# A change to a kernel

A Trainium2 kernel in raw Bass. Each change is traced through the code before it is run; then its result is given, and at the end why.

## The inputs

From the reference program:

~~~python
kernel_name = 'mk_perceiver_d1_seqx_r2_4f2c6f'
~~~

The reference program's inputs, by name, type and shape:

~~~text
x: float32 [8, 128, 512]
ctx_768: float32 [8, 2048, 384]
mask_BxS2_bk0: bool [8, 2048]
L0_xattn_W_q: float32 [512, 512]
L0_xattn_W_k: float32 [384, 512]
L0_xattn_W_v: float32 [384, 512]
L0_xattn_W_o: float32 [512, 512]
L0_xattn_b_o: float32 [512]
L0_attn_Wq: float32 [512, 1024]
L0_attn_Wkv: float32 [512, 2048]
L0_attn_Wo: float32 [1024, 512]
L0_ffn_w_gate: float32 [2048, 512]
L0_ffn_w_up: float32 [2048, 512]
L0_ffn_w_down: float32 [512, 2048]
~~~

## The kernel

This version passes the check below. Parts that the changes do not touch are left out, as marked.

~~~python
from contextlib import ExitStack
import concourse.bass as bass
from concourse import mybir
ALU = mybir.AluOpType
ACT = mybir.ActivationFunctionType
F32 = mybir.dt.float32
F32R = mybir.dt.float32r
BF16 = mybir.dt.bfloat16
I32 = mybir.dt.int32
U8 = mybir.dt.uint8
AX_X = mybir.AxisListType.X
P = 128
# ... lines 13 to 15 left out
EPS = 1e-5
CLIP = 1e-5
START = 3
def kernel_body(nc, x, ctx_768, mask, xa_wq, xa_wk, xa_wv, xa_wo, xa_bo,
                                at_wq, at_wkv, at_wo, w_gate, w_up, w_down, out):
    B, N, D = x.shape
    S, CD = ctx_768.shape[1:]
    DK, CK = D // P, CD // P
    H, DH = xa_wq.shape[1] // 64, 64
# ... lines 25 to 27 left out
    F = w_gate.shape[0]
    FK, FC = F // P, F // 512
    CHUNK = 512
    NC = S // CHUNK
    CT = CHUNK // P
    G = N // 16
    PIECE = 1024
# ... lines 35 to 38 left out
    tern_dram = nc.dram_tensor("tern_dram", [G, P, 3 * PIECE], BF16, kind="Internal").ap()
    with ExitStack() as ctx:
        def sb(name, shape, dt=F32):
            return ctx.enter_context(nc.sbuf_tensor(name, shape, dt))
# ... lines 43 to 48 left out
        neg_half = sb("neg_half", [P, B])
        stats = sb("stats", [P, 2, 6])
        mv = sb("mv", [P, B, 2])
        var_eps = sb("var_eps", [P, B])
        rstd = sb("rstd", [P, B])
        chunk_any = sb("chunk_any", [B, NC])
        batch_any = sb("batch_any", [B, 1])
        weight4 = sb("weight4", [B, NC])
        code_f = sb("code_f", [B, NC])
        code_i = sb("code_i", [B, 1], I32)
        code_row = sb("code_row", [1, B], I32)
        weight16 = sb("weight16", [1, B])
        code_rf = sb("code_rf", [1, B])
        code_sum = sb("code_sum", [1, 2])
# ... lines 63 to 69 stand in the diff
        negm_old = sb("negm_old", [P, H])
        shift = sb("shift", [P, H])
        alpha = sb("alpha", [P, H])
        csum = sb("csum", [P, H])
        l_all = sb("l_all", [P, B, H])
# ... lines 75 to 81 left out
        wmean = sb("wmean", [P, 3])
        nmean = sb("nmean", [P, 3])
        wscale = sb("wscale", [P, 3])
        qs = sb("qs", [P, 2, 16])
        BASE = 25600
        assert nc.sbuf_base <= BASE, nc.sbuf_base
        def at(name, kib, *dims, dt=F32):
            return nc.alloc_sbuf_tensor_at(name, [P, *dims], dt, offset=BASE + 1024 * kib)
# ... lines 90 to 96 left out
        x_all = at("x_all", 0, B, D)
        ln_T = Split("ln_T", 16, DK, G * P)
        wk = Split("wk", 48, CK, D)
        wv = Split("wv", 60, CK, D)
        wo = Split("wo", 72, DK, D)
# ... lines 102 to 109 left out
        xo = at("xo", 158, D)
        xn_c = at("xn_c", 160, D)
        on_c = at("on_c", 162, D)
        o_all = at("o_all", 164, B, D)
        qT_all = at("qT_all", 180, DK, B * P)
        bo = at("bo", 196, D)
        wq = Split("wq", 164, DK, D)
# ... lines 117 to 119 left out
        wq_raw = at("wq_raw", 138, DK, D)
        wk_raw = at("wk_raw", 146, CK, D)
        wv_raw = at("wv_raw", 130, CK, D)
        wo_raw = at("wo_raw", 108, DK, D)
        mask_all = at("mask_all", 158, S, dt=U8)
        wv2_raw = at("wv2_raw", 180, DK, HD2)
        wv2 = Split("wv2", 88, DK, HD2)
# ... lines 127 to 137 left out
        wqk_raw = at("wqk_raw", 8, 2 * DK, P)
        wqk = Split("wqk", 80, 2 * DK, P)
        tern_raw = at("tern_raw", 172, 2, 3 * PIECE)
        w_T = at("w_T", 16, 2, DK, F, dt=BF16)
        wd_T = at("wd_T", 124, FK, D, dt=BF16)
        tstage = at("tstage", 140, 2, 3 * PIECE, dt=BF16)
        o_g = at("o_g", 152, 2, HD2)
        oT = Split("oT", 160, 2, HD2)
# ... lines 146 to 152 stand in the diff
        bank = [ctx.enter_context(nc.psum_tensor(f"bank{i}", [P, 512], F32)) for i in range(8)]
        bank_b = [b[:, :].bitcast(BF16) for b in bank]
# ... lines 155 to 157 left out
        def sems(engine, names):
            made = [ctx.enter_context(nc.semaphore(n)) for n in names.split()]
# ... lines 160 to 191 stand in the diff
        def own(eng, s, base, ins, n):
            ins.then_inc(s, 1)
            eng.wait_ge(s, START + base + n)
        def live_chunks(eng):
            eng.wait_ge(code_packed, START + 1)
            low_half = eng.value_load(code[0:1, 0:1], min_val=0, max_val=65535)
# ... lines 198 to 207 left out
        def f32(ap):
            return ap.bitcast(F32)
# ... lines 210 to 216 left out
        def rows(w):
            return w.rearrange("(k p) n -> p k n", p=P)
        def within(n):
            return n if isinstance(n, int) else n & (B - 1)
        def tile_of(t, n):
            return t[:, bass.ds(within(n), 1), :].rearrange("p a d -> p (a d)")
        def raw_piece(m, w):
            return tern_raw[:, bass.ds(m & 1, 1), w * PIECE:(w + 1) * PIECE].rearrange("p a n -> p (a n)")
        def heads(ap):
            return ap.rearrange("p (h o) -> p h o", o=1).broadcast_to([P, H, DH])
# ... lines 227 to 244 stand in the diff
            def load_chunk(first_key):
                first_word = first_key * CD
                if not isinstance(first_key, int):
                    first_key, first_word = sp.snap(first_key), sp.snap(first_word)
                all_turned, all_read = sp.snap(turned), sp.snap(read)
                sp.wait_ge(cxT_ps, all_turned)
                sp.wait_ge(bias_done, all_read)
                sp.dma_start(cx[:], ctx_v[:, bass.ds(first_word, CHUNK * CD)].rearrange(
                    "a (p t d) -> p (a t) d", p=P, d=CD)).then_inc(cx_in, 16)
                sp.dma_start(mask_row[:], mask_v[:, bass.ds(first_key, CHUNK)]).then_inc(mrow_in, 16)
            bits = live_chunks(sp)
            with sp.Fori(0, B) as b:
                live = next_batch(sp, bits)
                with sp.Fori(0, NC) as c:
                    with sp.If(((live >> c) & 1) != 0):
                        load_chunk((b * NC + c) * CHUNK)
# ... lines 261 to 267 stand in the diff
                sp.dma_start(x_mid_dram[bass.ds(b, 1)].rearrange("a p d -> p (a d)"), tile_of(x_all, b)).then_inc(x_mid_out, 16)
            sp.wait_ge(lnT_lo, START + B)
            sp.wait_ge(x_mid_out, 16 * B)
            for g in range(G):
                if g >= 2:
                    sp.wait_ge(absw_done, START + g - 1)
                to = absw[g % 2]
# ... lines 275 to 281 stand in the diff
                to, piece = tern_raw[:, bass.ds(slot, 1), :].rearrange("p a n -> p (a n)"), bass.ds(piece, 1)
                for w, (view, t) in enumerate(((gate_v, 2), (up_v, 2), (down_v, DK))):
                    sp.dma_start(to[:, w * PIECE:(w + 1) * PIECE].rearrange("p (t i) -> p t i", t=t),
                                 view[piece].rearrange("a p t i -> p (a t) i")).then_inc(traw_in, 16)
            def weights_ahead(m, more):
                column, mid, ahead, slot = sp.snap(m * P + P), sp.snap(m), sp.snap((m + 2) & (G - 1)), sp.snap(m & 1)
                all_weights = sp.snap(48 * (m + 2))
                sp.wait_ge(wqk_lo, START + m + 1)
                sp.dma_start(wqk_raw[:, 0:DK, :], wq2_v[:, :, bass.ds(column, P)]).then_inc(wqk_in, 16)
                sp.dma_start(wqk_raw[:, DK:2 * DK, :], wkv_v[:, :, bass.ds(column, P)]).then_inc(wqk_in, 16)
# ... lines 292 to 294 left out
                sp.dma_start(tern_dram[bass.ds(mid, 1)].rearrange("a p n -> p (a n)"), tern[:]).then_inc(tern_out, 16)
                if more:
# ... lines 297 to 303 stand in the diff
            load_weights(1, 1)
            with sp.Fori(0, PAIRS - 2) as m:
                weights_ahead(m, True)
            weights_ahead(PAIRS - 2, False)
            sp.wait_ge(tern_done, START + PAIRS)
# ... lines 309 to 322 stand in the diff
                sp.wait_ge(y_done, START + g + 1)
                for b in range(B):
                    sp.dma_start(out[b:b + 1, bass.ds(first, 16), :].rearrange("a q d -> q (a d)"),
                                 x_all[16 * b:16 * b + 16, bass.ds(tile, 1), :].rearrange("q a d -> q (a d)")).then_inc(y_out, 16)
            sp.wait_ge(y_out, 16 * B * G)
        @block.gpsimd
        def _(pool):
# ... lines 330 to 342 left out
            for m in (ident, ident_b):
                nc.gpsimd.affine_select(out=m[:], in_=m[:], compare_op=ALU.not_equal, fill=1.0, base=0,
                                        pattern=[[-1, P]], channel_multiplier=1).then_inc(consts, 1)
            v = onehot[:].rearrange("k (a q) -> k a q", q=16)
            nc.gpsimd.affine_select(out=v, in_=v, compare_op=ALU.not_equal, fill=1.0, base=0,
                                    pattern=[[0, P // 16], [-1, 16]], channel_multiplier=1).then_inc(consts, 1)
            v = block_mask[:].rearrange("k (a q) -> k a q", q=16)
            nc.gpsimd.affine_select(out=v, in_=v, compare_op=ALU.not_equal, fill=0.0, base=0,
                                    pattern=[[0, CHUNK // 16], [-1, 16]], channel_multiplier=1).then_inc(consts, 1)
            def rsqrt(b, var, done):
                pool.wait_ge(var, START + b + 1)
# ... lines 354 to 365 stand in the diff
                residual(b)
            rsqrt(B - 1, var_c, rstd_c)
            with pool.Fori(0, G) as g:
                rsqrt(g, var_f, rstd_f)
        @block.tensor
        def _(pe):
# ... lines 372 to 412 left out
                queries(B // 2 - 1, u)
# ... lines 414 to 421 stand in the diff
                pe.wait_ge(cx_in, 16 * n + 16)
                pe.wait_ge(v_dve, START + 2 * n)
                pe.wait_ge(v_act, START + 2 * n)
                for i in range(CK):
                    for t in range(CT):
# ... lines 427 to 446 left out
            def chunk(b, n):
                ahead = pe.snap(n + 1)
                def scores(h):
# ... lines 450 to 457 left out
                    to = bank[3 + h % 2][:]
# ... lines 459 to 533 left out
            with pe.Fori(0, B) as b:
# ... lines 535 to 540 left out
                with pe.If(b > 1):
                    turn_norm(b - 2)
                pe.wait_ge(o_done, START + chunks)
                with pe.If(b > 0):
                    project_output(b - 1)
                turn_output(b)
# ... lines 547 to 553 stand in the diff
                    pe.wait_ge(v2_act, START + 2 * t + u - 1)
                    pe.wait_ge(v2_dve, START + 2 * t + u - 1)
                    for half in range(2):
                        product(bank[2 * u + half][:], lambda k, w: part(lnT_g, w)[:, u, k * P:(k + 1) * P],
                                lambda k, w: part(wv2, w)[:, k, half * 512:half * 512 + 512], DK).then_inc(v2_ps, 1)
# ... lines 559 to 662 left out
            def up_gate(n, u):
                pe.wait_ge(xqT_done, START + n + 1)
                for c in range(FC):
                    for which, s, used in ((0, g_ps, sg_done), (1, u_ps, h_done)):
                        pe.wait_ge(used, START + FC * n + c - 1)
                        for k in range(DK):
                            last = mm(bank[3 + 2 * which + c % 2][:], xqT[:, u, k * P:(k + 1) * P],
                                      w_T[:, which, k, c * 512:c * 512 + 512], start=(k == 0), stop=(k == DK - 1))
                        last.then_inc(s, 1)
            def down(n):
                pe.wait_ge(hqT_done, START + 2 * n + 2)
                pe.wait_ge(y_done, START + n)
                for k in range(FK):
                    last = mm(bank[7][:], hqT[:, k * P:(k + 1) * P], wd_T[:, k, :], start=(k == 0), stop=(k == FK - 1))
                last.then_inc(y_ps, 1)
            turn_x(0, 0)
            up_gate(0, 0)
            turn_x(1, 1)
            up_gate(1, 1)
            with pe.Fori(1, G // 2) as t:
# ... lines 683 to 692 left out
        def _(act):
            start(act, "act")
            cp, fn = nc.scalar.copy, nc.scalar.activation
# ... lines 696 to 701 left out
            def q_copy(t, u):
                act.wait_ge(q_ps, START + 2 * t + u + 1)
                act.wait_ge(qT_ps, START + 2 * t + u - 1)
                cp(q_a[:, u, :], bank[2 + u][:]).then_inc(q_done, 1)
            x_high(0, 0)
            x_high(0, 1)
            with act.Fori(1, B // 2) as t:
                for u in range(2):
                    q_copy(t - 1, u)
# ... lines 711 to 723 stand in the diff
            def context_high(n):
                for i in range(CK):
                    act.wait_ge(cxT_ps, START + CK * n + i + 1)
                    cp(cxT.hi[:, i, :], bank[i][:]).then_inc(cxT_hi, 1)
            def key_high(n, g):
                act.wait_ge(kT_ps, START + DK * n + g + 1)
                cp(kT.hi[:, g, :], key_bank[g][:]).then_inc(kT_hi, 1)
# ... lines 731 to 733 left out
            def chunk(b, n):
                ahead = act.snap(n + 1)
# ... lines 736 to 771 left out
            def norm_high(b):
                act.wait_ge(lnT_ps, START + b + 1)
                to = ln_T.hi[:].rearrange("p k (g i q) -> p k g i q", i=B, q=16)[:, :, :, bass.ds(within(b), 1), :]
                cp(to.rearrange("p k g a q -> p k (g a) q"),
                   bank[6][:].rearrange("p (k g q) -> p k g q", k=DK, q=16)).then_inc(lnT_hi, 1)
            def projected(b):
                act.wait_ge(xo_ps, START + b + 1)
                act.wait_ge(x_mid, START + b)
                cp(xo[:], bank[7][:]).then_inc(xo_done, 1)
            def query_high(b, chunks):
                act.wait_ge(s_ps, START + H * chunks)
                cp(qT.hi[:], qT_all[:, :, bass.ds(within(b) * P, P)]).then_inc(qT_hi, 1)
# ... lines 784 to 790 left out
            with act.Fori(0, B) as b:
                live = next_batch(act, bits)
                with act.Fori(0, NC) as c:
# ... lines 794 to 808 stand in the diff
            act.wait_ge(lnT_hi, START + B)
            def group_copy(g, u):
                act.wait_ge(v2_ps, START + 2 * g - 2)
# ... lines 812 to 829 stand in the diff
                cp(qT2[:, half, :], bank[0][:]).then_inc(qT2_done, 1)
# ... lines 831 to 843 left out
            def ternary_round(m):
                for w in range(3):
                    act.wait_ge(tern_clipped, START + 3 * m + w + 1)
                    piece = raw_piece(m, w)
# ... lines 848 to 852 left out
            def pair(m, first):
# ... lines 854 to 862 left out
                if isinstance(m, int):
                    weights_high(m + 1)
                else:
                    with act.If(m < PAIRS - 1):
                        weights_high(m + 1)
                exp2(m, 1, 0)
# ... lines 869 to 875 stand in the diff
            prob_copy(PAIRS - 1, 1)
            act.wait_ge(o2_done, START + 2 * PAIRS)
            with act.Fori(0, G // 2) as t:
                for u in range(2):
                    n = 2 * t + u
                    act.wait_ge(oT_ps, START + 4 * t)
                    cp(o_g[:, u, :], o_tok[:, bass.ds(n, 1), :].rearrange("p a n -> p (a n)")).then_inc(og_done, 1)
# ... lines 883 to 892 left out
            def quantised_x(n, u):
                act.wait_ge(xr_done, START + n + 1)
                act.wait_ge(xqT_ps, START + n - 1)
                fn(xq[:, u, :], xn_f[:, u, :], ACT.Copy, bias=-ROUND).then_inc(xq_done, 1)
# ... lines 897 to 914 left out
            def mlp_tile(n, u, first, steady):
                x_copy(n, u)
                if steady:
                    h_copy(n - 2)
                silu(n, u, 0)
                if not first:
                    quantised_h(n - 1, 1 - u)
                silu(n, u, 1)
                silu(n, u, 2)
# ... lines 924 to 942 stand in the diff
        @block.vector
        def _(dve):
            start(dve, "dve")
            ts, tt, red, tc = nc.vector.tensor_scalar, nc.vector.tensor_tensor, nc.vector.tensor_reduce, nc.vector.tensor_copy
            stt = nc.vector.scalar_tensor_tensor
            settles = []
            def settle():
                i = len(settles)
                settles.append(i)
# ... lines 952 to 982 stand in the diff
                ts(xn_a[:, u, :], tile_of(x_all, n), mv[:, bass.ds(n, 1), 0], rstd[:, bass.ds(n, 1)],
                   ALU.subtract, ALU.mult).then_inc(xn_a_done, 1)
            def x_low(t, u):
                dve.wait_ge(xnT_hi, START + 2 * t + u + 1)
                low(xnT_a.lo[:, u, :], bank[u][:], xnT_a.hi[:, u, :]).then_inc(xnT_lo, 1)
            def qT_copy(t, u):
# ... lines 989 to 1017 stand in the diff
                return o_all[:, bass.ds(b, 1), :].rearrange("p a (h d) -> p (a h) d", h=H)
            def l_of(b):
                return l_all[:, bass.ds(b, 1), :].rearrange("p a h -> p (a h)")
            def mask_bias(n):
                dve.wait_ge(mrow_in, 16 * n + 16)
                dve.wait_ge(s_ps, START + H * n)
                ts(bias_row[:].rearrange("a (t p) -> a p t", t=CT), mask_row[:].rearrange("a (p t) -> a p t", t=CT),
                   BIG, -BIG, ALU.mult, ALU.add).then_inc(bias_done, 1)
# ... lines 1026 to 1032 left out
            def chunk(b, n):
                ahead = dve.snap(n + 1)
# ... lines 1035 to 1047 left out
                one = lambda ins, i: own(dve, update_step, 2 * n, ins, i)
# ... lines 1049 to 1103 left out
            def norm(b):
                dve.wait_ge(rstd_c, START + b + 1)
                dve.wait_ge(lnT_ps, START + b)
                ts(xn_c[:], tile_of(x_all, b), mv[:, 0, 0:1], rstd[:, bass.ds(within(b), 1)], ALU.subtract, ALU.mult).then_inc(xn_c_done, 1)
            def query_low(b):
                dve.wait_ge(qT_hi, START + b + 1)
                low(qT.lo[:], qT_all[:, :, bass.ds(within(b) * P, P)], qT.hi[:]).then_inc(qT_lo, 1)
                nc.vector.memset(negm_old[:], UNSEEN).then_inc(unseen_done, 1)
            mask_bias(0)
            query_low(0)
# ... lines 1114 to 1119 stand in the diff
                with dve.Fori(0, NC) as c:
                    with dve.If(((live >> c) & 1) != 0):
                        chunk(b, dve.snap(done))
                        dve.reg_add(done, done, 1)
                chunks = dve.snap(done)
                with dve.If(b > 1):
                    norm_stats(b - 2)
# ... lines 1127 to 1143 stand in the diff
                    g = 2 * t + u
                    dve.wait_ge(absw_in[u], 48 * t + 48)
                    red(asum[:, bass.ds(g, 1), :].rearrange("p a w -> p (a w)"), absw[u][:], AX_X, ALU.add,
# ... lines 1147 to 1152 stand in the diff
            dve.wait_ge(mean_ps, START + 1)
            one(ts(wmean[:], bank[4][:, 0:3], 1.0 / (F * D), CLIP, ALU.mult, ALU.max), 1)
# ... lines 1155 to 1163 stand in the diff
                tc(kT2[:, half, :], bank[1][:]).then_inc(kT2_done, 1)
            def top2(m, half, j):
                unit = 2 * half + j
                dve.wait_ge(s2_ps, START + 4 * m + unit + 1)
                red(amax2[:, j, :], bank[2 + j][:].rearrange("p (g q) -> p g q", q=P), AX_X, ALU.max).then_inc(amax2_done, 1)
                dve.wait_ge(amax2_done, START + 4 * m + unit + 1)
                ts(nmax2[:, j, :], amax2[:, j, :], -SCALE, None, ALU.mult).then_inc(nmax2_done, 1)
# ... lines 1171 to 1191 left out
            def output_weights_low(m):
                dve.wait_ge(wo2_hi, START + m + 1)
                to = lambda s: s[:, bass.ds(m, 1), :].rearrange("p a n -> p (a n)")
                low(to(wo2.lo), wo2_raw[:], to(wo2.hi)).then_inc(wo2_lo, 1)
            def pair(m, first):
# ... lines 1197 to 1208 left out
                else:
                    with dve.If(m < PAIRS - 1):
                        weights_low(m + 1)
                top2(m, 1, 0)
                top2(m, 1, 1)
# ... lines 1214 to 1259 stand in the diff
                dve.wait_ge(u_ps, START + FC * n + c + 1)
                if c == 0:
                    dve.wait_ge(hq_done, START + n - 1)
                stt(h_f[:, u, c * 512:c * 512 + 512], bank[5 + c % 2][:], qs[:, u, 4:5], sg[:, c % 2, :],
                    ALU.mult, ALU.mult).then_inc(h_done, 1)
                dve.wait_ge(h_done, START + FC * n + c + 1)
                red(qs[:, u, 8 + c:9 + c], h_f[:, u, c * 512:c * 512 + 512], AX_X, ALU.max,
                    apply_absolute_value=True).then_inc(habs_step, 1)
            def quantise(n, u):
                one = lambda ins, i: own(dve, habs_step, 9 * n, ins, i)
# ... lines 1270 to 1280 left out
            def mlp_tile(n, u, steady, ahead):
                scales(n, u)
                hidden(n, u, 0)
                ahead(ln_a)
                hidden(n, u, 1)
                ahead(ln_b)
                hidden(n, u, 2)
                ahead(ln_c)
                hidden(n, u, 3)
# ... lines 1290 to 1306 stand in the diff
        'L0_attn_Wq', 'L0_attn_Wkv', 'L0_attn_Wo', 'L0_ffn_w_gate', 'L0_ffn_w_up', 'L0_ffn_w_down']
_OUTS = [((8, 128, 512), 'float32')]
# ... lines 1309 to 1326 left out
~~~

## The check

Each version is built for the chip and then run in the instruction-level simulator with its race detector on. The run must end, and the outputs must be finite and agree with the reference within bounds. A version can fail by a data race, a semaphore race, a deadlock, NaN or inf, wrong values, a read of memory that it has not written, or a refusal by the build. The simulator fills memory that was never written with NaN and refuses most reads of bytes that still belong to an earlier tile. The race detector takes semaphore waits and drains, with what follows from them, as order. Queue order serves between TensorE's matmuls and transposes, except in the row-tile case below; on another engine it does not order a compute instruction's write after an earlier compute instruction's read, whatever the distance. It also counts as data races, when nothing orders them, two engines on one PSUM bank and 32-partition quadrant, reads included; two matmuls from different row tiles of one tiling mode into one bank and quadrant; and two Pool instructions in which different Q7 cores both read or both write the same 16 partitions, the cores being counted from each operand's start partition. A wait on an engine's compute instruction covers its earlier compute instructions. Most reads of SBUF or PSUM bytes last written under another tensor's name are refused, padding included.

## Change 1, to the kernel above

~~~diff
--- before.py
+++ after.py
@@ -63,7 +63,7 @@
         code = sb("code", [1, 2], I32)
         mask_row = sb("mask_row", [1, CHUNK], U8)
         bias_row = sb("bias_row", [1, CHUNK], BF16)
-        settled = sb("settled", [P, 20])
+        settled = sb("settled", [P, 24])
         settled_p = sb("settled_p", [P, 1])
         cmax = sb("cmax", [P, H])
         negm = sb("negm", [P, H])
@@ -146,7 +146,7 @@
         h_f = at("h_f", 48, 2, F)
         hq = at("hq", 64, F, dt=BF16)
         hqT = at("hqT", 68, F, dt=BF16)
-        xn_f = at("xn_f", 72, 2, D)
+        xn_f = at("xn_f", 180, 2, D)
         xq = at("xq", 76, 2, D, dt=BF16)
         xqT = at("xqT", 78, 2, D, dt=BF16)
         sg = at("sg", 80, 2, 512)
@@ -160,32 +160,33 @@
             if engine:
                 started.setdefault(engine, []).extend(made)
             return made
-        (x_in, wq_in, wk_in, wv_in, wo_in, bo_in, mask_in, code_out, code_in, cx_in, mrow_in, x_mid_out, wv2_in,
+        (x_in0, x_in, wq_in, wk_in, wv_in, wo_in, bo_in, mask_in, code_out, code_in, cx_in, mrow_in, x_mid_out, wv2_in,
          absw_in0, absw_in1, xg_in, wqk_in, wo2_in, traw_in, tern_out, tst_in0, tst_in1, y_out, consts, const_step) = sems(
-            None, "x_in wq_in wk_in wv_in wo_in bo_in mask_in code_out code_in cx_in mrow_in x_mid_out wv2_in "
+            None, "x_in0 x_in wq_in wk_in wv_in wo_in bo_in mask_in code_out code_in cx_in mrow_in x_mid_out wv2_in "
             "absw_in0 absw_in1 xg_in wqk_in wo2_in traw_in tern_out tst_in0 tst_in1 y_out consts const_step")
         absw_in, tst_in = [absw_in0, absw_in1], [tst_in0, tst_in1]
         (xnT_ps, q_ps, qT_ps, cxT_ps, kT_ps, s_ps, v_ps, pT_ps, pv_ps, onT_ps, lnT_ps, xo_ps, v2_ps, mean_ps, qk_ps,
          s2_ps, pT2_ps, o2_ps, oT_ps, y2_ps, wT_ps, xqT_ps, g_ps, u_ps, hqT_ps, y_ps) = sems(
             "pe", "xnT_ps q_ps qT_ps cxT_ps kT_ps s_ps v_ps pT_ps pv_ps onT_ps lnT_ps xo_ps v2_ps mean_ps qk_ps "
             "s2_ps pT2_ps o2_ps oT_ps y2_ps wT_ps xqT_ps g_ps u_ps hqT_ps y_ps")
-        (wq_hi, wkv_hi, wo_hi, xnT_hi, q_done, qT_hi, cxT_hi, kT_hi, v_act, p_done, alpha_done, pT_act, onT_hi, lnT_hi, xo_done,
+        (wq_hi, xnT_hi, q_done, qT_hi, cxT_hi, kT_hi, v_act, p_done, alpha_done, pT_act, onT_hi, lnT_hi, xo_done,
          wv2_hi, lnTg_done, v2_act, wqk_hi, qT2_done, p2_done, pT2_act, tern_rounded, wo2_hi, og_done, oT_hi, wT_act,
          xq_done, xqT_done, sg_done, hq_done, hqT_done) = sems(
-            "act", "wq_hi wkv_hi wo_hi xnT_hi q_done qT_hi cxT_hi kT_hi v_act p_done alpha_done pT_act onT_hi lnT_hi xo_done "
+            "act", "wq_hi xnT_hi q_done qT_hi cxT_hi kT_hi v_act p_done alpha_done pT_act onT_hi lnT_hi xo_done "
             "wv2_hi lnTg_done v2_act wqk_hi qT2_done p2_done pT2_act tern_rounded wo2_hi og_done oT_hi wT_act "
             "xq_done xqT_done sg_done hq_done hqT_done")
-        (code_made, code_packed, flag_step, ln_step, var_a, xn_a_done, wq_lo, wkv_lo, wo_lo, xnT_lo, qTall_done, zeroed, unseen_done,
+        (code_made, code_packed, flag_step, ln_step, var_a, xn_a_done, wq_lo, xnT_lo, qTall_done, unseen_done,
          qT_lo, bias_done, cxT_lo, kT_lo, cmax_done, negm_done, v_dve, shift_done, update_step, l_done, pT_dve, o_done,
          rinv_done, on_done, onT_lo, lnT_lo, ln_step_c, var_c, xn_c_done, wv2_lo, absw_done, v2_dve, asum_done, mean_step,
          wscale_done, wqk_lo, kT2_done, amax2_done, nmax2_done, pT2_dve, rsum2_done, o2_done, tern_clipped, tern_done,
-         wo2_lo, oT_lo, x2_done, wT_dve, ln_step_f, var_f, xr_done, fg_done, h_done, habs_step, h_round, y_done) = sems(
-            "dve", "code_made code_packed flag_step ln_step var_a xn_a_done wq_lo wkv_lo wo_lo xnT_lo qTall_done zeroed unseen_done "
+         wo2_lo, oT_lo, x2_done, wT_dve, ln_step_f, scale_step, var_f, xr_done, fg_done, h_done, habs_step, h_round, y_done) = sems(
+            "dve", "code_made code_packed flag_step ln_step var_a xn_a_done wq_lo xnT_lo qTall_done unseen_done "
             "qT_lo bias_done cxT_lo kT_lo cmax_done negm_done v_dve shift_done update_step l_done pT_dve o_done "
             "rinv_done on_done onT_lo lnT_lo ln_step_c var_c xn_c_done wv2_lo absw_done v2_dve asum_done mean_step "
             "wscale_done wqk_lo kT2_done amax2_done nmax2_done pT2_dve rsum2_done o2_done tern_clipped tern_done "
-            "wo2_lo oT_lo x2_done wT_dve ln_step_f var_f xr_done fg_done h_done habs_step h_round y_done")
-        (rstd_a, x_mid_step, x_mid, rstd_c, rstd_f) = sems("pool", "rstd_a x_mid_step x_mid rstd_c rstd_f")
+            "wo2_lo oT_lo x2_done wT_dve ln_step_f scale_step var_f xr_done fg_done h_done habs_step h_round y_done")
+        (rstd_a, w_hi, w_lo, zeroed, biased, settle_p, x_mid, rstd_c, rstd_f) = sems(
+            "pool", "rstd_a w_hi w_lo zeroed biased settle_p x_mid rstd_c rstd_f")
         def start(eng, name):
             for s in started[name]:
                 eng.sem_inc(s, START)
@@ -227,18 +228,18 @@
         block = ctx.enter_context(nc.Block())
         @block.sync
         def _(sp):
-            sp.dma_start(x_all[:, 0:2, :], x[0:2].rearrange("b p d -> p b d")).then_inc(x_in, 16)
-            sp.dma_start(mask_all[0:B, :], mask).then_inc(mask_in, 16)
+            sp.dma_start(x_all[:, 0:2, :], x[0:2].rearrange("b p d -> p b d")).then_inc(x_in0, 16)
             sp.dma_start(wq_raw[:], rows(xa_wq)).then_inc(wq_in, 16)
             sp.dma_start(x_all[:, 2:B, :], x[2:B].rearrange("b p d -> p b d")).then_inc(x_in, 16)
+            sp.dma_start(mask_all[0:B, :], mask).then_inc(mask_in, 16)
+            sp.dma_start(wk_raw[:], rows(xa_wk)).then_inc(wk_in, 16)
+            sp.dma_start(wv_raw[:], rows(xa_wv)).then_inc(wv_in, 16)
+            sp.dma_start(wo_raw[:], rows(xa_wo)).then_inc(wo_in, 16)
+            sp.dma_start(bo[:], xa_bo.rearrange("(a n) -> a n", a=1).broadcast_to([P, D])).then_inc(bo_in, 16)
             sp.wait_ge(code_made, START + 1)
             sp.dma_start(code_dram.rearrange("a b -> b a"), code_i[:]).then_inc(code_out, 16)
-            sp.dma_start(wk_raw[:], rows(xa_wk)).then_inc(wk_in, 16)
-            sp.dma_start(wv_raw[:], rows(xa_wv)).then_inc(wv_in, 16)
             sp.wait_ge(code_out, 16)
             sp.dma_start(code_row[:], code_dram).then_inc(code_in, 16)
-            sp.dma_start(wo_raw[:], rows(xa_wo)).then_inc(wo_in, 16)
-            sp.dma_start(bo[:], xa_bo.rearrange("(a n) -> a n", a=1).broadcast_to([P, D])).then_inc(bo_in, 16)
             turned, read = sp.alloc_register("sp_turned"), sp.alloc_register("sp_read")
             sp.reg_mov(turned, START)
             sp.reg_mov(read, START)
@@ -261,7 +262,7 @@
                         sp.reg_add(turned, turned, CK)
                         sp.reg_add(read, read, 1)
             load_chunk(0)
-            sp.wait_ge(qT_lo, START + B + 1)
+            sp.wait_ge(qT_lo, START + B)
             sp.dma_start(wv2_raw[:], wkv_v[:, :, HD2:2 * HD2]).then_inc(wv2_in, 16)
             with sp.Fori(0, B) as b:
                 sp.wait_ge(x_mid, START + b + 1)
@@ -275,7 +276,7 @@
                 sp.dma_start(to[:, 0, :].rearrange("p (t i) -> p t i", t=2), gate_v[g]).then_inc(absw_in[g % 2], 16)
                 sp.dma_start(to[:, 1, :].rearrange("p (t i) -> p t i", t=2), up_v[g]).then_inc(absw_in[g % 2], 16)
                 sp.dma_start(to[:, 2, :].rearrange("p (t i) -> p t i", t=DK), down_v[g]).then_inc(absw_in[g % 2], 16)
-                if g == 1:
+                if g == 0:
                     sp.dma_start(wqk_raw[:, 0:DK, :], wq2_v[:, :, 0:P]).then_inc(wqk_in, 16)
                     sp.dma_start(wqk_raw[:, DK:2 * DK, :], wkv_v[:, :, 0:P]).then_inc(wqk_in, 16)
             def load_weights(piece, slot):
@@ -297,7 +298,7 @@
                     load_weights(ahead, slot)
                 sp.wait_ge(wo2_lo, START + m + 1)
                 sp.dma_start(wo2_raw[:], at_wo[bass.ds(column, P), :]).then_inc(wo2_in, 16)
-            sp.wait_ge(wv2_lo, START + 1)
+            sp.wait_ge(wv2_lo, START + DK)
             load_weights(0, 0)
             sp.dma_start(wo2_raw[:], at_wo[0:P, :]).then_inc(wo2_in, 16)
             sp.wait_ge(traw_in, 48)
@@ -309,14 +310,19 @@
             sp.dma_start(tern_dram[PAIRS - 1], tern[:]).then_inc(tern_out, 16)
             sp.wait_ge(tern_out, 16 * PAIRS)
             sp.wait_ge(o2_ps, START + 4 * PAIRS)
+            def load_ternary(piece, u, turned):
+                sp.wait_ge(wT_ps, turned)
+                sp.dma_start(tstage[:, u, :], tern_dram[bass.ds(piece, 1)].rearrange("a p n -> p (a n)")).then_inc(tst_in[u], 16)
+            for u in range(2):
+                load_ternary(u, u, START)
             for b in range(B):
                 sp.dma_start(x_all[16 * b:16 * b + 16, :, :],
                              x_mid_dram[b].rearrange("(g q) d -> q g d", q=16)).then_inc(xg_in, 16)
-            with sp.Fori(0, G // 2) as t:
+            with sp.Fori(1, G // 2) as t:
+                pieces = [sp.snap(2 * t + u) for u in range(2)]
+                turned = sp.snap(START + 6 * t)
                 for u in range(2):
-                    piece = sp.snap(2 * t + u)
-                    sp.wait_ge(wT_ps, START + 6 * t)
-                    sp.dma_start(tstage[:, u, :], tern_dram[bass.ds(piece, 1)].rearrange("a p n -> p (a n)")).then_inc(tst_in[u], 16)
+                    load_ternary(pieces[u], u, turned)
             with sp.Fori(0, G) as g:
                 first = sp.snap(16 * g)
                 tile = sp.snap(g)
@@ -354,12 +360,28 @@
                 nc.gpsimd.tensor_tensor(rstd[:, bass.ds(within(b), 1)], var_eps[:, bass.ds(within(b), 1)], neg_half[:, 0:1], ALU.pow).then_inc(done, 1)
             def residual(b):
                 pool.wait_ge(xo_done, START + b + 1)
-                own(pool, x_mid_step, b, nc.gpsimd.tensor_tensor(xo[:], xo[:], bo[:], ALU.add), 1)
                 nc.gpsimd.tensor_tensor(settled_p[:], ones[:, 0:1], ones[:, 0:1], ALU.mult)
                 nc.gpsimd.tensor_tensor(tile_of(x_all, b), tile_of(x_all, b), xo[:], ALU.add).then_inc(x_mid, 1)
-            pool.wait_ge(var_a, START + 1)
-            nc.gpsimd.tensor_tensor(rstd[:], var_eps[:], neg_half[:], ALU.pow).then_inc(rstd_a, 1)
+            for i, tiles in enumerate((slice(0, 2), slice(2, B))):
+                pool.wait_ge(var_a, START + i + 1)
+                nc.gpsimd.tensor_tensor(rstd[:, tiles], var_eps[:, tiles], neg_half[:, tiles], ALU.pow).then_inc(rstd_a, 1)
+                if i == 0:
+                    for n, (raw, to, loaded) in enumerate(((wk_raw, wk, wk_in), (wv_raw, wv, wv_in))):
+                        pool.wait_ge(loaded, 16)
+                        own(pool, w_hi, n, nc.gpsimd.tensor_copy(to.hi[:], raw[:]), 1)
+            for n, (raw, to, loaded) in enumerate(((wk_raw, wk, wk_in), (wv_raw, wv, wv_in), (wo_raw, wo, wo_in))):
+                if n == 2:
+                    pool.wait_ge(loaded, 16)
+                    own(pool, w_hi, n, nc.gpsimd.tensor_copy(to.hi[:], raw[:]), 1)
+                nc.gpsimd.tensor_tensor(to.lo[:], raw[:], f32(to.hi[:]), ALU.subtract).then_inc(w_lo, 1)
+            pool.wait_ge(q_ps, START + B)
+            nc.gpsimd.memset(o_all[:], 0.0).then_inc(zeroed, 1)
+            nc.gpsimd.memset(l_all[:], 0.0).then_inc(zeroed, 1)
             pool.wait_ge(bo_in, 16)
+            pool.wait_ge(xn_a_done, START + B)
+            for b in range(B):
+                nc.gpsimd.tensor_tensor(x_all[:, b, :], x_all[:, b, :], bo[:], ALU.add).then_inc(biased, 1)
+            pool.wait_ge(biased, START + B)
             residual(0)
             with pool.Fori(1, B) as b:
                 rsqrt(b - 1, var_c, rstd_c)
@@ -414,8 +436,7 @@
             for u in range(2):
                 turn_queries(B // 2 - 1, u)
             pe.wait_ge(qTall_done, START + B)
-            pe.wait_ge(wkv_lo, START + 2)
-            pe.wait_ge(wo_lo, START + 1)
+            pe.wait_ge(w_lo, START + 3)
             done = pe.alloc_register("pe_chunks")
             pe.reg_mov(done, 0)
             def turn_context(n):
@@ -547,7 +568,7 @@
             project_output(B - 1)
             turn_norm(B - 2)
             turn_norm(B - 1)
-            pe.wait_ge(wv2_lo, START + 1)
+            pe.wait_ge(wv2_lo, START + DK)
             with pe.Fori(0, G // 2) as t:
                 for u in range(2):
                     pe.wait_ge(lnTg_done, START + 2 * t + u + 1)
@@ -711,13 +732,7 @@
                     x_high(t, u)
             q_copy(B // 2 - 1, 0)
             q_copy(B // 2 - 1, 1)
-            for raw, to, loaded in ((wk_raw, wk, wk_in), (wv_raw, wv, wv_in)):
-                act.wait_ge(loaded, 16)
-                cp(to.hi[:], raw[:]).then_inc(wkv_hi, 1)
-            act.wait_ge(wo_in, 16)
-            cp(wo.hi[:], wo_raw[:]).then_inc(wo_hi, 1)
-            act.wait_ge(wo_lo, START + 1)
-            act.wait_ge(wkv_lo, START + 2)
+            act.wait_ge(w_lo, START + 3)
             act.wait_ge(qTall_done, START + B)
             done = act.alloc_register("act_chunks")
             act.reg_mov(done, 0)
@@ -794,15 +809,20 @@
                     with act.If(((live >> c) & 1) != 0):
                         chunk(b, act.snap(done))
                         act.reg_add(done, done, 1)
-                query_high(b + 1, act.snap(done))
+                with act.If(b < B - 1):
+                    query_high(b + 1, act.snap(done))
                 with act.If(b > 1):
                     norm_high(b - 2)
                 with act.If(b > 0):
                     projected(b - 1)
                 output_high(b)
-            projected(B - 1)
             act.wait_ge(wv2_in, 16)
-            cp(wv2.hi[:], wv2_raw[:]).then_inc(wv2_hi, 1)
+            act.wait_ge(kT_lo, START + DK * act.snap(done) + DK)
+            act.wait_ge(v_ps, START + CT * act.snap(done) + 2)
+            for k in range(DK):
+                if k == DK - 1:
+                    projected(B - 1)
+                cp(wv2.hi[:, k, :], wv2_raw[:, k, :]).then_inc(wv2_hi, 1)
             norm_high(B - 2)
             norm_high(B - 1)
             act.wait_ge(lnT_lo, START + B)
@@ -812,18 +832,19 @@
                 tokens = bass.ds(within(g) * P, P)
                 cp(lnT_g.hi[:, u, :].rearrange("p (k q) -> p k q", q=P), f32(ln_T.hi[:, :, tokens]))
                 cp(lnT_g.lo[:, u, :].rearrange("p (k q) -> p k q", q=P), f32(ln_T.lo[:, :, tokens])).then_inc(lnTg_done, 1)
+            def weights_high(m):
+                act.wait_ge(wqk_in, 32 * m + 32)
+                act.wait_ge(qk_ps, START + 4 * m)
+                cp(wqk.hi[:], wqk_raw[:]).then_inc(wqk_hi, 1)
             group_copy(0, 0)
             group_copy(1, 1)
+            weights_high(0)
             with act.Fori(0, G // 2) as t:
                 for u in range(2):
                     g = 2 * t + u
                     act.wait_ge(v2_ps, START + 2 * g + 1)
                     cp(v_all[:, bass.ds(g, 1), 0:512].rearrange("p a n -> p (a n)"), bank[2 * u][:]).then_inc(v2_act, 1)
                     group_copy(g + 2, u)
-            def weights_high(m):
-                act.wait_ge(wqk_in, 32 * m + 32)
-                act.wait_ge(qk_ps, START + 4 * m)
-                cp(wqk.hi[:], wqk_raw[:]).then_inc(wqk_hi, 1)
             def query_copy(m, half):
                 act.wait_ge(qk_ps, START + 4 * m + (0 if half == 0 else 2) + 1)
                 act.wait_ge(s2_ps, START + 4 * m + 2 * half - 2)
@@ -869,7 +890,6 @@
                 exp2(m, 1, 1)
                 output_weights_high(m)
             act.wait_ge(v2_act, START + G)
-            weights_high(0)
             pair(0, True)
             with act.Fori(1, PAIRS) as m:
                 pair(m, False)
@@ -924,19 +944,17 @@
                 silu(n, u, 3)
             act.wait_ge(y2_ps, START + G)
             quantised_x(0, 0)
+            quantised_x(1, 1)
             mlp_tile(0, 0, True, False)
-            quantised_x(1, 1)
+            quantised_x(2, 0)
             mlp_tile(1, 1, False, False)
-            quantised_x(2, 0)
+            quantised_x(3, 1)
             with act.Fori(1, G // 2) as t:
                 for u in range(2):
                     m = 2 * t + u
                     mlp_tile(m, u, False, True)
-                    if u == 0:
-                        quantised_x(m + 1, 1)
-                    else:
-                        with act.If(t < G // 2 - 1):
-                            quantised_x(m + 1, 0)
+                    with act.If(t < G // 2 - 1):
+                        quantised_x(m + 2, u)
             h_copy(G - 2)
             quantised_h(G - 1, 1)
             h_copy(G - 1)
@@ -952,31 +970,11 @@
                 nc.vector.memset(settled[:, i:i + 1], 0.0)
             def low(to, of, hi):
                 return tt(to, of, f32(hi), ALU.subtract)
-            dve.wait_ge(mask_in, 16)
-            dve.wait_ge(consts, 10)
-            one = lambda ins, n: own(dve, flag_step, 0, ins, n)
-            one(red(chunk_any[:], mask_all[0:B, :].rearrange("b (c j) -> b c j", c=NC), AX_X, ALU.max), 1)
-            one(red(batch_any[:], chunk_any[:], AX_X, ALU.max), 2)
-            one(ts(batch_any[:], batch_any[:], -1.0, 1.0, ALU.mult, ALU.add), 3)
-            one(ts(chunk_any[:], chunk_any[:], batch_any[:, 0:1], None, ALU.max), 4)
-            one(tt(code_f[:], chunk_any[:], weight4[:], ALU.mult), 5)
-            one(red(batch_any[:], code_f[:], AX_X, ALU.add), 6)
-            tc(code_i[:], batch_any[:]).then_inc(code_made, 1)
-            dve.wait_ge(x_in, 32)
             one = lambda ins, n: own(dve, ln_step, 0, ins, n)
-            for b in range(B):
+            dve.wait_ge(x_in0, 16)
+            def statistics(b):
                 one(nc.vector.bn_stats(stats[:, b % 2, :], x_all[:, b, :]), 2 * b + 1)
                 one(nc.vector.bn_aggr(mv[:, b, :], stats[:, b % 2, :]), 2 * b + 2)
-            ts(var_eps[:], mv[:, :, 1], EPS, None, ALU.add).then_inc(var_a, 1)
-            dve.wait_ge(wq_hi, START + 1)
-            low(wq.lo[:], wq_raw[:], wq.hi[:]).then_inc(wq_lo, 1)
-            dve.wait_ge(code_in, 16)
-            one = lambda ins, n: own(dve, flag_step, 6, ins, n)
-            one(tc(code_rf[:], code_row[:]), 1)
-            one(tt(code_rf[:], code_rf[:], weight16[:], ALU.mult), 2)
-            one(red(code_sum[:], code_rf[:].rearrange("a (w b) -> a w b", w=2), AX_X, ALU.add), 3)
-            tc(code[:], code_sum[:]).then_inc(code_packed, 1)
-            dve.wait_ge(rstd_a, START + 1)
             def norm_a(t, u):
                 dve.wait_ge(xnT_ps, START + 2 * t + u - 1)
                 n = 2 * t + u
@@ -989,29 +987,52 @@
                 dve.wait_ge(qT_ps, START + 2 * t + u + 1)
                 tc(qT_all[:, :, bass.ds((2 * t + u) * P, P)],
                    bank[4 + u][:].rearrange("p (k q) -> p k q", q=P)).then_inc(qTall_done, 1)
-            for step in (norm_a, x_low):
-                step(0, 0)
-                step(0, 1)
-            with dve.Fori(1, B // 2) as t:
-                norm_a(t, 0)
-                norm_a(t, 1)
+            statistics(0)
+            statistics(1)
+            ts(var_eps[:, 0:2], mv[:, 0:2, 1], EPS, None, ALU.add).then_inc(var_a, 1)
+            dve.wait_ge(rstd_a, START + 1)
+            norm_a(0, 0)
+            norm_a(0, 1)
+            x_low(0, 0)
+            x_low(0, 1)
+            dve.wait_ge(wq_hi, START + 1)
+            low(wq.lo[:], wq_raw[:], wq.hi[:]).then_inc(wq_lo, 1)
+            dve.wait_ge(x_in, 16)
+            for b in range(2, B):
+                statistics(b)
+            ts(var_eps[:, 2:B], mv[:, 2:B, 1], EPS, None, ALU.add).then_inc(var_a, 1)
+            dve.wait_ge(mask_in, 16)
+            dve.wait_ge(consts, 10)
+            one = lambda ins, n: own(dve, flag_step, 0, ins, n)
+            one(red(chunk_any[:], mask_all[0:B, :].rearrange("b (c j) -> b c j", c=NC), AX_X, ALU.max), 1)
+            dve.wait_ge(rstd_a, START + 2)
+            norm_a(1, 0)
+            norm_a(1, 1)
+            one(red(batch_any[:], chunk_any[:], AX_X, ALU.max), 2)
+            one(ts(batch_any[:], batch_any[:], -1.0, 1.0, ALU.mult, ALU.add), 3)
+            one(ts(chunk_any[:], chunk_any[:], batch_any[:, 0:1], None, ALU.max), 4)
+            one(tt(code_f[:], chunk_any[:], weight4[:], ALU.mult), 5)
+            one(red(batch_any[:], code_f[:], AX_X, ALU.add), 6)
+            tc(code_i[:], batch_any[:]).then_inc(code_made, 1)
+            with dve.Fori(1, B // 2 - 1) as t:
                 x_low(t, 0)
                 x_low(t, 1)
                 qT_copy(t - 1, 0)
                 qT_copy(t - 1, 1)
-            qT_copy(B // 2 - 1, 0)
-            qT_copy(B // 2 - 1, 1)
-            for i, (raw, to) in enumerate(((wk_raw, wk), (wv_raw, wv))):
-                dve.wait_ge(wkv_hi, START + i + 1)
-                low(to.lo[:], raw[:], to.hi[:]).then_inc(wkv_lo, 1)
-            dve.wait_ge(wo_hi, START + 1)
-            low(wo.lo[:], wo_raw[:], wo.hi[:]).then_inc(wo_lo, 1)
+                norm_a(t + 1, 0)
+                norm_a(t + 1, 1)
+            dve.wait_ge(code_in, 16)
+            one = lambda ins, n: own(dve, flag_step, 6, ins, n)
+            one(tc(code_rf[:], code_row[:]), 1)
+            one(tt(code_rf[:], code_rf[:], weight16[:], ALU.mult), 2)
+            one(red(code_sum[:], code_rf[:].rearrange("a (w b) -> a w b", w=2), AX_X, ALU.add), 3)
+            tc(code[:], code_sum[:]).then_inc(code_packed, 1)
+            x_low(B // 2 - 1, 0)
+            x_low(B // 2 - 1, 1)
+            for n in (B - 4, B - 3, B - 2, B - 1):
+                qT_copy(n // 2, n % 2)
             dve.wait_ge(qTall_done, START + B)
-            dve.wait_ge(wo_lo, START + 1)
-            dve.wait_ge(wkv_lo, START + 2)
-            nc.vector.memset(o_all[:], 0.0).then_inc(zeroed, 1)
-            nc.vector.memset(l_all[:], 0.0).then_inc(zeroed, 1)
-            dve.wait_ge(zeroed, START + 2)
+            dve.wait_ge(w_lo, START + 3)
             done = dve.alloc_register("dve_chunks")
             dve.reg_mov(done, 0)
             def o_of(b):
@@ -1114,6 +1135,7 @@
             context_low(0)
             for g in range(DK):
                 key_low(0, g)
+            dve.wait_ge(zeroed, START + 2)
             bits = live_chunks(dve)
             with dve.Fori(0, B) as b:
                 live = next_batch(dve, bits)
@@ -1127,17 +1149,23 @@
                 normalise(b, chunks)
                 with dve.If(b > 1):
                     norm(b - 2)
-                query_low(b + 1)
+                with dve.If(b < B - 1):
+                    query_low(b + 1)
                 with dve.If(b > 1):
                     norm_low(b - 2)
                 output_low(b)
+            def values_low(k):
+                dve.wait_ge(wv2_hi, START + k + 1)
+                low(wv2.lo[:, k, :], wv2_raw[:, k, :], wv2.hi[:, k, :]).then_inc(wv2_lo, 1)
+            values_low(0)
             norm_stats(B - 2)
+            values_low(1)
             norm(B - 2)
-            dve.wait_ge(wv2_hi, START + 1)
-            low(wv2.lo[:], wv2_raw[:], wv2.hi[:]).then_inc(wv2_lo, 1)
             norm_low(B - 2)
             norm_stats(B - 1)
+            values_low(2)
             norm(B - 1)
+            values_low(3)
             norm_low(B - 1)
             with dve.Fori(0, G // 2) as t:
                 for u in range(2):
@@ -1147,6 +1175,10 @@
                         apply_absolute_value=True).then_inc(absw_done, 1)
                     dve.wait_ge(v2_ps, START + 2 * g + 2)
                     tc(v_all[:, bass.ds(g, 1), 512:1024].rearrange("p a n -> p (a n)"), bank[2 * u + 1][:]).then_inc(v2_dve, 1)
+            def weights_low(m):
+                dve.wait_ge(wqk_hi, START + m + 1)
+                low(wqk.lo[:], wqk_raw[:], wqk.hi[:]).then_inc(wqk_lo, 1)
+            weights_low(0)
             dve.wait_ge(absw_done, START + G)
             one = lambda ins, n: own(dve, mean_step, 0, ins, n)
             red(asum3[:], asum[:].rearrange("p g w -> p w g"), AX_X, ALU.add).then_inc(asum_done, 1)
@@ -1155,9 +1187,6 @@
             one(ts(nmean[:], wmean[:], -1.0, None, ALU.mult), 2)
             nc.vector.reciprocal(wscale[:], wmean[:]).then_inc(wscale_done, 1)
             dve.wait_ge(wscale_done, START + 1)
-            def weights_low(m):
-                dve.wait_ge(wqk_hi, START + m + 1)
-                low(wqk.lo[:], wqk_raw[:], wqk.hi[:]).then_inc(wqk_lo, 1)
             def key_copy2(m, half):
                 dve.wait_ge(qk_ps, START + 4 * m + 2 * half + 2)
                 dve.wait_ge(s2_ps, START + 4 * m + 2 * half - 2)
@@ -1214,46 +1243,52 @@
                 ternary_finish(m)
                 output_weights_low(m)
             dve.wait_ge(v2_dve, START + G)
-            weights_low(0)
             pair(0, True)
             with dve.Fori(1, PAIRS) as m:
                 pair(m, False)
             prob_copy2(PAIRS - 1, 1)
             output2(PAIRS - 1)
-            dve.wait_ge(xg_in, 16 * B)
-            with dve.Fori(0, G // 2) as t:
-                for u in range(2):
-                    n = 2 * t + u
-                    for half in range(2):
-                        dve.wait_ge(oT_hi, START + 2 * n + half + 1)
-                        low(oT.lo[:, u, half * 512:half * 512 + 512], bank[half][:],
-                            oT.hi[:, u, half * 512:half * 512 + 512]).then_inc(oT_lo, 1)
-                    dve.wait_ge(wT_ps, START + 3 * n + 2)
-                    tc(w_T[:, 1, :, bass.ds(n * 256, 256)], bank_b[5].rearrange("p (k c) -> p k c", k=DK)).then_inc(wT_dve, 1)
-                    dve.wait_ge(y2_ps, START + n + 1)
-                    tt(tile_of(x_all, n), tile_of(x_all, n), bank[2 + u][:], ALU.add).then_inc(x2_done, 1)
-            dve.wait_ge(x2_done, START + G)
             def ln_a(n, u):
                 settle()
-                own(dve, ln_step_f, 8 * n, nc.vector.bn_stats(stats[:, u, :], tile_of(x_all, n)), 1)
+                own(dve, ln_step_f, 7 * n, nc.vector.bn_stats(stats[:, u, :], tile_of(x_all, n)), 1)
                 settle()
-                own(dve, ln_step_f, 8 * n, nc.vector.bn_aggr(mv[:, u, :], stats[:, u, :]), 2)
+                own(dve, ln_step_f, 7 * n, nc.vector.bn_aggr(mv[:, u, :], stats[:, u, :]), 2)
                 ts(var_eps[:, bass.ds(within(n), 1)], mv[:, u, 1:2], EPS, None, ALU.add).then_inc(var_f, 1)
             def ln_b(n, u):
-                one = lambda ins, i: own(dve, ln_step_f, 8 * n, ins, i)
+                one = lambda ins, i: own(dve, ln_step_f, 7 * n, ins, i)
                 dve.wait_ge(rstd_f, START + n + 1)
                 dve.wait_ge(xq_done, START + n - 1)
                 one(ts(xn_f[:, u, :], tile_of(x_all, n), mv[:, u, 0:1], rstd[:, bass.ds(within(n), 1)], ALU.subtract, ALU.mult), 3)
                 red(qs[:, u, 0:1], xn_f[:, u, :], AX_X, ALU.max, apply_absolute_value=True).then_inc(ln_step_f, 1)
             def ln_c(n, u):
-                one = lambda ins, i: own(dve, ln_step_f, 8 * n, ins, i)
-                dve.wait_ge(ln_step_f, START + 8 * n + 4)
+                one = lambda ins, i: own(dve, ln_step_f, 7 * n, ins, i)
+                dve.wait_ge(ln_step_f, START + 7 * n + 4)
                 one(ts(qs[:, u, 1:2], qs[:, u, 0:1], CLIP, 1.0 / 127.0, ALU.max, ALU.mult), 5)
                 one(nc.vector.reciprocal(qs[:, u, 2:3], qs[:, u, 1:2]), 6)
                 one(ts(xn_f[:, u, :], xn_f[:, u, :], qs[:, u, 2:3], 127.0, ALU.mult, ALU.min), 7)
                 ts(xn_f[:, u, :], xn_f[:, u, :], -128.0, ROUND, ALU.max, ALU.add).then_inc(xr_done, 1)
+            def project_tile(t, u, meanwhile=None):
+                n = 2 * t + u
+                for half in range(2):
+                    dve.wait_ge(oT_hi, START + 2 * n + half + 1)
+                    low(oT.lo[:, u, half * 512:half * 512 + 512], bank[half][:],
+                        oT.hi[:, u, half * 512:half * 512 + 512]).then_inc(oT_lo, 1)
+                dve.wait_ge(wT_ps, START + 3 * n + 2)
+                tc(w_T[:, 1, :, bass.ds(n * 256, 256)], bank_b[5].rearrange("p (k c) -> p k c", k=DK)).then_inc(wT_dve, 1)
+                if meanwhile:
+                    meanwhile()
+                dve.wait_ge(xg_in, 16 * B)
+                dve.wait_ge(y2_ps, START + n + 1)
+                tt(tile_of(x_all, n), tile_of(x_all, n), bank[2 + u][:], ALU.add).then_inc(x2_done, 1)
+            with dve.Fori(0, G // 2 - 1) as t:
+                project_tile(t, 0)
+                project_tile(t, 1)
+            dve.wait_ge(x2_done, START + G - 2)
+            project_tile(G // 2 - 1, 0, lambda: (ln_a(0, 0), ln_b(0, 0), ln_c(0, 0)))
+            project_tile(G // 2 - 1, 1, lambda: (ln_a(1, 1), ln_b(1, 1), ln_c(1, 1)))
+            dve.wait_ge(x2_done, START + G)
             def scales(n, u):
-                own(dve, ln_step_f, 8 * n, ts(qs[:, u, 4:5], qs[:, u, 1:2], wmean[:, 1:2], None, ALU.mult), 8)
+                own(dve, scale_step, n, ts(qs[:, u, 4:5], qs[:, u, 1:2], wmean[:, 1:2], None, ALU.mult), 1)
                 ts(qs[:, u, 3:4], qs[:, u, 1:2], wmean[:, 0:1], None, ALU.mult).then_inc(fg_done, 1)
             def hidden(n, u, c):
                 dve.wait_ge(sg_done, START + FC * n + c + 1)
@@ -1290,17 +1325,14 @@
                 if steady:
                     result(n - 2, u)
                 quantise(n, u)
-            ln_a(0, 0)
-            ln_b(0, 0)
-            ln_c(0, 0)
-            mlp_tile(0, 0, False, lambda step: step(1, 1))
-            mlp_tile(1, 1, False, lambda step: step(2, 0))
+            mlp_tile(0, 0, False, lambda step: step(2, 0))
+            mlp_tile(1, 1, False, lambda step: step(3, 1))
             with dve.Fori(1, G // 2) as t:
-                mlp_tile(2 * t, 0, True, lambda step: step(2 * t + 1, 1))
-                def ahead(step):
-                    with dve.If(t < G // 2 - 1):
-                        step(2 * t + 2, 0)
-                mlp_tile(2 * t + 1, 1, True, ahead)
+                for u in range(2):
+                    def ahead(step):
+                        with dve.If(t < G // 2 - 1):
+                            step(2 * t + u + 2, u)
+                    mlp_tile(2 * t + u, u, True, ahead)
             result(G - 2, 0)
             result(G - 1, 1)
 _INS = ['x', 'ctx_768', 'mask_BxS2_bk0', 'L0_xattn_W_q', 'L0_xattn_W_k', 'L0_xattn_W_v', 'L0_xattn_W_o', 'L0_xattn_b_o',
~~~

### Trace

1. The diff, hunk by hunk.
 - `settled` grows from 20 to 24 columns, and `xn_f` moves from 72 to 180 KiB.
 - Semaphores: new `x_in0`, `w_hi`, `w_lo`, `biased`, `settle_p`, `scale_step`; `zeroed` becomes Pool's.
 - sp: loads reordered, `qT_lo` target B, `wqk_raw` loaded at g == 0, `wv2_lo` target DK, ternary prefetch ahead of the x reload.
 - Pool: splits wk, wv and wo into hi and lo, zeroes `o_all` and `l_all`, pre-adds `bo`.
 - PE: waits `w_lo` and `wv2_lo` START+DK.
 - ACT: weight copies gone, guarded `query_high`, `wv2.hi` by k, early `weights_high(0)`, `quantised_x` two tiles ahead.
 - DVE: reordered front end, `values_low(k)`, early `weights_low(0)`, LayerNorm of tiles 0 and 1 inside the last projections, ln base 7.

2. Does `settled` suffice? `ln_a` was expanded 5 times in Python and is now expanded 6 (two in projection, two static, two in the loop). At two settles each that is 2 more columns, and 4 were added. The growth is 16 bytes. The semaphore total rises by 1 (+1, −2, −2, +4).

3. `xn_f` is 2*512*4 = 4 KiB at 180–184. `tern_raw` slot 0 covers 172–184 and `oT` covers 160–176. The first write is `ln_b(0,0)` in projection, after every `ternary_finish`; sp had passed `tern_done` START+PAIRS before the loads whose data the projection consumes. The write precedes the `red` under the same name. Placements in lines 127 to 137 are left out.

4. Front statistics, B = 8. `statistics` uses the late-bound `one`, but all eight calls precede its rebinding to `flag_step`, so `ln_step` runs 1..16. Tiles 0,1 read after `x_in0` 16, tiles 2..7 after `x_in` 16. `var_a` 1 gates Pool's columns 0:2 and 2 gates 2:8; `norm_a(1,·)` waits `rstd_a` START+2.

5. DVE loop `Fori(1, 3)`. t=1: `x_low(1)`, `qT_copy(0)`, `norm_a(2)`. t=2: `x_low(2)`, `qT_copy(1)`, `norm_a(3)`. Then `x_low(3)` and copies of n = 4,5,6,7. This is the old order, so `norm_a(t+1,u)`, needing `xnT_ps` 2t+u+1, adds nothing to what `x_low(t,u)` consumed.

6. Could `wq_lo`, now after `x_low(0,·)`, deadlock? It would if PE waited for it before the first transposes. That placement is in lines 372 to 412, left out. sp's `code_made` wait is met before the DVE loop and the other weight DMAs now stand ahead of it; `code_in` is awaited after the loop. No printed cycle appears.

7. Pool weights. `own(pool, w_hi, n, ..., 1)` waits START+n+1, so each subtraction sees its finished hi half. That matters because the Trainium skill's GPSIMD page says consecutive Pool instructions are not a barrier. The three `w_lo` increments match START+3 on PE, ACT and DVE. All operands are SBUF, legal for Pool. Whether wk.hi at 48 or wv.hi at 60 overlaps `xn_a` or `xnT_a` depends on lines left out.

8. Does the `o_all` memset hit `wq`? Both cover 164–180. `pool.wait_ge(q_ps, START + B)` comes after PE's last use of `wq`, whose writes precede through `wq_lo`. DVE waits `zeroed` START+2 before its batch loop. Ordered.

9. Bias: `x_all` += `bo` waits `bo_in` and `xn_a_done` START+8; the last `norm_a` also covers the earlier `bn_stats`. `residual(0)` comes after `biased` START+8. Its `settled_p` rewrite at b follows the earlier one through `xo_done` b+1, since ACT's `projected` waits `x_mid` START+b. `settle_p` is only initialised.

10. `qT_lo`: one initial `query_low` plus seven guarded ones makes 8, matching `START + B`; ACT's guard gives the same count. The last `qT_all` read is `query_low(7)`, so `wv2_raw` at 180–196 is loaded after it. A PE or chunk wait for a ninth would show only in lines left out.

11. `wv2.hi` at 88–104 is now written before `xo_ps` START+B for k = 0..2. `kT_lo` START+DK*done+DK is met by the initial keys plus one look-ahead set per chunk, if the unseen chunk body does that; the names `ahead` and the dummy `load_chunk(0)` fit. `v_ps` START+CT*done+2 expects two look-ahead value products; that body is left out. Is `onT` under k = 0..2? Its line is left out, and `projected(B-1)` precedes k = 3.

12. Tail cycle? ACT gives `wv2_hi` 1..3, then `projected(7)` needs `xo_ps` 8 and `x_mid` START+7. DVE: `values_low(0)`, `norm_stats(6)`, `values_low(1)`, `norm(6)`, `norm_low(6)`. Pool `rsqrt(6)` then `residual(7)` needs `xo_done` 8 from ACT; PE's `project_output(7)` precedes `turn_norm(6)`. `norm_stats(7)` gets `x_mid` 8 and `values_low(3)` gets hi 4. It closes with `wv2_lo` START+4.

13. Early `wqk`: the `wqk_raw` DMA (8–12 KiB, inside `x_all`) comes after `lnT_lo` START+B and `x_mid_out`, so `x_all` is done. `wqk` 80–88 overlaps `wo` 72–88; ACT already waited `xo_ps` START+B in `projected(7)`, and DVE's lo follows `wqk_hi`. The DMA at g == 0 needs no `absw_done`, so ACT is not stuck.

14. Ternary prefetch: both waits on `wT_ps` START hold at once, after `tern_out` and `o2_ps` as before. The loop t = 1..3 uses START+6t. DVE waits `xg_in` before touching `x_all`.

15. LayerNorm: tile n makes increments 1,2,3,4,5,6,7, so base 7n fits; tiles come 0,1,2,...,7. Projection t = 3, u = 0 follows `x2_done` START+6, which covers tiles 0 and 1.

16. Same-slot lookahead: `mlp_tile(n,u)` runs `ln_c(n+2,u)`, writing `qs[:, u, 1:2]` that `scales(n)` read in its second `ts`. VectorE queue order does not close this, but `dve.wait_ge(h_done, START + FC * n + c + 1)` in `hidden` covers that earlier read. `xn_f[:, u]` is protected by `xq_done` START+n+1. Last trip t = 3: both guards skip, on ACT and DVE alike. `scale_step` base n gives 1 per tile.

17. ACT: `quantised_x(n+2)` comes after all four silus of n, so `hidden(n,·,3)` is not held. It waits `xqT_ps` START+n+1, met before `x_copy(n)`.

18. Forecast: no fault is established. The riskiest access is the `wv2.hi` write before the last projection, guarded by `act.wait_ge(kT_lo, START + DK * act.snap(done) + DK)` and the `v_ps` line; next is the unseen PE placement of `wq_lo`. Counts balance in all printed places, so a pass is expected.

Verdict before the run: it passes the check (chance of passing: 71 in 100).

### Result

The version failed with a data race.

~~~text
PsumBankConflict: PSUM bank conflict (core 0): PE WRITE(bank3) and the earlier DVE READ(bank3) both use PSUM bank 3, partitions 0-31, and nothing orders them: the earlier instruction is DVE instruction #700 and engine PE is only synchronized with DVE instructions through #699.
Prior Instruction I-4270 : DVE TensorTensor wait:S[y2_ps]>=11 out=[dt.float32@x_all_49_set+3584:[[4096, 128], [1, 512]]] in=[dt.float32@x_all_49_set+3584:[[4096, 128], [1, 512]], dt.float32@bank3_set:[[512, 128], [1, 512]]] op=AluOpType.add  update:S[x2_done]++1
Current Instruction I-1962 :  PE Matmult wait:S[sg_done]>=2 out=[dt.float32@bank3_set:[[512, 128], [1, 512]]] in=[dt.bfloat16@w_T_108_set:[[16384, 128], [1, 512]], dt.bfloat16@xqT_119_set:[[1024, 128], [1, 128]]] start_tensor_calc=True stop_tensor_calc=False tile_size=(128, 128) tile_position=(0, 0) 
~~~

## Trying a fix

The earlier access is the DVE add in `project_tile`: its `y2_ps` target 11 is START + 7 + 1, so n = 7, u = 1, and it reads `bank[2 + u]`, bank 3. The PE write waits `sg_done` 2, START - 1, so it is the first gate matmul of `up_gate(0, 0)`, into `bank[3]`. Before the change all LayerNorm followed `dve.wait_ge(x2_done, START + G)`, so `xqT_done` carried that add. The line with `lambda: (ln_a(1, 1), ln_b(1, 1), ln_c(1, 1))` puts tile 1's `xr_done` just before the add, so PE can know DVE only to #699, not #700. PE needs the last `x2_done`. A wait before `turn_x(0, 0)` covers the first transposes and both early `up_gate` calls, and leaves the early LayerNorm in place.

~~~diff
--- before.py
+++ after.py
@@ -697,4 +697,5 @@
                     last = mm(bank[7][:], hqT[:, k * P:(k + 1) * P], wd_T[:, k, :], start=(k == 0), stop=(k == FK - 1))
                 last.then_inc(y_ps, 1)
+            pe.wait_ge(x2_done, START + G)
             turn_x(0, 0)
             up_gate(0, 0)
~~~

`x2_done` starts at START and gains one per projected tile, so START + G is reached only by the n = 7 add; PE then writes bank 3 after that read. DVE reaches the add from `y2_ps` and Pool's `rstd_f`, without any MLP matmul, so no cycle appears. No space or count changes. What remains is a later fault in the two-tile lookahead, likely only where left-out `quantise` lines read `qs` columns now rewritten early. Chance of passing: 83 in 100.

The patched version passed the check.

The pass confirms that waiting for the last `x2_done` removes the reported race; the patched version was not run on a chip. It cures the fault with more order than bank 3 needs: a wait between `turn_x(0, 0)` and `up_gate(0, 0)` stands before the conflicting matmul too, and the chosen place also holds the first transposes behind the last add. The bodies of `turn_x` and `x_copy` are left out, so the chain to `xqT_done` and the banks of the transposes are inferred from the names and from the message, which reports only the gate matmul. "all LayerNorm" holds for the MLP's only: `norm_stats` and `norm` come earlier.

## Why change 1 failed

The check's rule decides: two engines on one PSUM bank and 32-partition quadrant need order, reads included. Before the change, the chain from DVE's `xr_done` through ACT to `xqT_done` supplied it, because the quantised tiles came after the adds. The Trainium skill's PSUM page says that hardware does not arbitrate and that overlap raises `PSUM_COLLISION` and mostly gives the reader wrong data, so a chip is exposed if the two overlap.

The trace in hindsight. The forecast was wrong. What step 15 states holds, but it fell short: it saw "Projection t = 3, u = 0 follows `x2_done` START+6" and checked only that the x tiles were ready for the early LayerNorm. It did not ask what the old position of `ln_a(0, 0)` had been ordering for other engines. Step 17 followed ACT's new lookahead but stopped before PE's use of the quantised tiles.

No step compared `bank[2 + u][:]` in `project_tile` with `bank[3 + 2 * which + c % 2][:]` in `up_gate`. ACT's `act.wait_ge(y2_ps, START + G)` could not help: it covers PE's product, not DVE's read of it. Step 18's riskiest access, `wv2.hi`, was not the fault; the counts in step 2 hold. Step 7's wait does order the two instructions, but the reason it gives does not apply: the hazard on that page is between different Q7 cores, and here each core reads only partitions that it wrote itself.

To carry over. When work is hoisted above a wait, list every consumer on other engines that was ordered through it, and for each PSUM bank and 32-partition quadrant that different engines use in the two phases find the waits or drains, direct or through a chain, that still order the old accesses, reads included, before the new ones. SBUF bytes need the same question where either access is a write.
